# A change to a kernel

A Trainium2 kernel in Tile for eight cores. Each change is traced through the code before it is run; then its result is given, and at the end why.

## The inputs

From the reference program:

~~~python
kernel_name = 'mk_seq_postln_d1_jaxref_r4_e78b05'
~~~

The reference program's inputs, by name, type and shape, before any split over the cores:

~~~text
L0_attn_x: bfloat16 [2, 4096, 256]
L0_attn_w_q: bfloat16 [256, 256]
L0_attn_w_k: bfloat16 [256, 256]
L0_attn_w_v: bfloat16 [256, 256]
L0_attn_g_q: bfloat16 [16]
L0_attn_g_k: bfloat16 [16]
L0_attn_w_o: bfloat16 [256, 256]
L0_attn_b_o: bfloat16 [256]
L0_attn_gamma: bfloat16 [256]
L0_attn_beta: bfloat16 [256]
L0_ffn_w_gate: bfloat16 [704, 256]
L0_ffn_w_up: bfloat16 [704, 256]
L0_ffn_w_down: bfloat16 [256, 704]
~~~

## The kernel

This version passes the check below. Parts that the changes do not touch are left out, as marked.

~~~python
import concourse.bass as bass
from concourse import mybir
from contextlib import ExitStack
F = mybir.dt.float32
B = mybir.dt.bfloat16
H = mybir.dt.float16
I32 = mybir.dt.int32
ACTF = mybir.ActivationFunctionType
ALU = mybir.AluOpType
AX = mybir.AxisListType
ET = mybir.EngineType
SHARP = 15.0
THR = 0.27
NT = 32
SLACK = 0.6
WARM = 1.0
DUTY = 960.0
MAGIC = 1.5 * 2.0**22
CHUNKS = ((0, 512), (512, 384), (896, 128))
SEGS = ((0,), (1,), (2,), (3,), (4, 5), (6, 7))
class Sched:
    def __init__(self):
        self.now = 0.0
        self.free = dict(dve=0.0, pool=0.0, pe=0.0, act=0.0)
        self.pm = 0.0
        self.holder = None
        self.credit = 0.0
        self.tasks = []
        self.limit = dict(proj=2, quant=2)
    def add(self, gen, kind=None):
        t = [gen, 0.0, None, kind]
        t[2] = next(gen)
        self.tasks.append(t)
        return t
    def live(self):
        seen = {}
        for t in list(self.tasks):
            seen[t[3]] = seen.get(t[3], 0) + 1
            if seen[t[3]] <= self.limit.get(t[3], 1):
                yield t
    def blocked(self, t):
        return t[2][1] in (1, 2) and self.holder is not None
    def _issue(self, t):
        chain, flag = t[2]
# ... lines 45 to 63 left out
        except StopIteration:
            self.tasks.remove(t)
            print('DBG done', t[0].__name__, round(self.now,1), round(t[1],1), flush=True)
    def step(self, dt, pe):
        self.free["pe"] = max(self.free["pe"], self.now) + pe
        n = 0
        progress = True
        while progress and n < 6:
            progress = False
            for t in self.live():
                if self.blocked(t):
                    continue
                chain, flag = t[2]
                first = chain[0][0] if chain else None
                ready = t[1]
                if flag in (1, 2):
                    ready = max(ready, self.pm)
                if first == "pe":
                    if ready > self.free["pe"] + 0.05:
                        continue
                    if self.free["pe"] + chain[0][1] * WARM > self.now + dt + SLACK:
                        continue
                    if any(self.free[e] > self.now + 1.6 for e, _ in chain[1:]):
                        continue
                elif first is not None:
                    if ready > max(self.now, self.free[first]) + 0.2 or self.free[first] > self.now + 1.2:
                        continue
                self._issue(t)
                n += 1
                progress = True
                break
        self.now += dt
    def force(self, t):
        print('DBG force', round(self.now,1), t[0].__name__, t[0].gi_frame.f_lineno, 'ready', round(t[1],1), t[2], {k:round(v,1) for k,v in self.free.items()}, round(self.pm,1), self.holder and self.holder[0].__name__, flush=True)
        if self.blocked(t):
            t = self.holder
        self.now = max(self.now, t[1], self.pm if t[2][1] in (1, 2) else 0.0)
        self._issue(t)
    def drain(self, until=None):
        while self.tasks and (until is None or until in self.tasks):
            best = None
            for t in self.live():
                if self.blocked(t):
                    continue
                r = max(t[1], self.pm if t[2][1] in (1, 2) else 0.0, self.now)
                if best is None or r < best[0] - 1e-9:
                    best = (r, t)
            self.now = max(self.now, best[0])
            self._issue(best[1])
def input_shard_spec():
    return {"L0_attn_x": ("core_a", None, None)}
def kernel(tc, ins, outs):
    nc = tc.nc
    out = outs[0]
    V, S, G, T = nc.vector, nc.scalar, nc.gpsimd, nc.tensor
    with ExitStack() as es:
        cp = es.enter_context(tc.sbuf_pool(name="const", bufs=1))
        wk = es.enter_context(tc.sbuf_pool(name="work", bufs=2))
        mp = es.enter_context(tc.sbuf_pool(name="mod", bufs=5))
        psS = es.enter_context(tc.psum_pool(name="psS", bufs=2))
        psA = es.enter_context(tc.psum_pool(name="psA", bufs=1))
        psM = es.enter_context(tc.psum_pool(name="psM", bufs=1))
        es.enter_context(tc.manual_schedule(engines={ET.PE, ET.Activation, ET.DVE, ET.Pool, ET.SP}))
        xs = ins["L0_attn_x"][0, :, :]
        xb = cp.tile([128, NT, 256], B, name="xb", tag="big")
        wraw = cp.tile([128, 3, 2, 256], B, name="wraw")
        gam = cp.tile([128, 2], B, name="gam")
        bet = cp.tile([128, 2], B, name="bet")
        grow = cp.tile([128, 2, 16], B, name="grow")
        bo = cp.tile([128, 256], B, name="bo")
        wo = cp.tile([128, 4, 256], B, name="wo")
        wgr = cp.tile([128, 2, 6, 256], B, name="wgr", tag="s8")
        wdr = cp.tile([128, 2, 704], B, name="wdr")
        xo = cp.tile([128, 8, 256], B, name="xo")
        def load_xb(b, eng):
            eng.dma_start(out=xb[:, 4 * b : 4 * b + 4, :], in_=xs[512 * b : 512 * b + 512, :].rearrange("(p t) d -> p t d", t=4))
        def load_w(i, n, eng):
            eng.dma_start(out=wraw[:, i], in_=ins["L0_attn_w_" + n][:, :].rearrange("(k p) n -> p k n", p=128))
        pre = cp.tile([128, 1], F, name="pre")
        load_xb(0, S)
        load_w(1, "k", S)
        S.dma_start(out=bet[:], in_=ins["L0_attn_beta"][:].rearrange("(k p) -> p k", p=128))
        load_w(2, "v", S)
        nc.sync.dma_start(out=gam[:], in_=ins["L0_attn_gamma"][:].rearrange("(k p) -> p k", p=128))
        pid = nc.sync.partition_id()
        def load_xo(q0, nq, eng):
            nt = nq // 128
            eng.dma_start(
                out=xo[:, q0 // 128 : q0 // 128 + nt, :],
                in_=xs[bass.ds((pid % 4) * 1024 + q0, nq), :].rearrange("(p t) d -> p t d", t=nt),
            )
        load_xo(*CHUNKS[0], nc.sync)
        load_w(0, "q", nc.sync)
        for i, n in enumerate(("q", "k")):
            nc.sync.dma_start(out=grow[:, i, :], in_=ins["L0_attn_g_" + n][:].unsqueeze(0).to_broadcast((128, 16)))
        for b in range(1, 8):
            load_xb(b, nc.sync)
        wov = ins["L0_attn_w_o"][:, :].rearrange("(b j e d) n -> j d b e n", b=2, j=4, e=2, d=16)
        for c in CHUNKS[1:]:
            load_xo(*c, nc.sync)
        wkeep = wraw[:, 0].rearrange("p k n -> p (k n)")
        nc.sync.dma_start(out=bo[:], in_=ins["L0_attn_b_o"][:].unsqueeze(0).to_broadcast((128, 256)))
        idb = cp.tile([128, 128], B, name="idb")
        idh = cp.tile([128, 128], H, name="idh")
        idf = cp.tile([128, 128], F, name="idf")
        bm = cp.tile([128, 8], F, name="bm")
        mk = cp.tile([128, 2], F, name="mk")
        gamf = cp.tile([128, 2], F, name="gamf")
        wqk = cp.tile([128, 2, 2, 256], B, name="wqk")
        betb = cp.tile([128, 2, 128], B, name="betb")
        bias = cp.tile([128, 2, 256], B, name="bias")
        Gk = cp.tile([128, 8], H, name="Gk")
        Gq = cp.tile([128, 2, 4, 32], H, name="Gq")
        Vp = cp.tile([128, NT, 2, 144], B, name="Vp")
# ... lines 178 to 180 left out
        G.affine_select(out=idf[:], in_=idf[:], compare_op=ALU.not_equal, fill=1.0, base=0, pattern=[[-1, 128]], channel_multiplier=1)
        V.tensor_copy(idb[:], idf[:])
        V.tensor_copy(idh[:], idf[:])
        cb = cp.tile([128, 2, 256], F, name="cb", tag="fa")
        Cg = cp.tile([128, 2, 256], B, name="Cg")
# ... lines 186 to 194 left out
        G.affine_select(out=bm[:], in_=bm[:], compare_op=ALU.is_ge, fill=0.0, base=0, pattern=[[-16, 8]], channel_multiplier=1)
        G.affine_select(out=bm[:], in_=bm[:], compare_op=ALU.is_ge, fill=0.0, base=15, pattern=[[16, 8]], channel_multiplier=-1)
        def late_memsets():
            G.memset(Vp[:, :, :, 128:144], 0.0)
            G.memset(wo[:], 0.0)
            G.memset(wgr[64:128, :, 5, :], 0.0)
            late_loads()
        def late_loads():
            for j in range(4):
                for b in range(2):
                    nc.sync.dma_start(out=wo[32 * j : 32 * j + 16, 2 * b : 2 * b + 2, :], in_=wov[j, :, b])
            for i, n in enumerate(("gate", "up")):
                w = ins["L0_ffn_w_" + n]
                nc.sync.dma_start(out=wgr[:, i, 0:5, :], in_=w[0:640, :].rearrange("(t p) d -> p t d", p=128))
                nc.sync.dma_start(out=wgr[0:64, i, 5, :], in_=w[640:704, :])
            nc.sync.dma_start(out=wdr[:], in_=ins["L0_ffn_w_down"][:, :].rearrange("(t p) d -> p t d", p=128))
        def consts2():
            m16 = cp.tile([128, 16], F, name="m16")
            gqf = cp.tile([128, 2], F, name="gqf")
            g1 = cp.tile([128, 2, 16], F, name="g1")
            gqm = cp.tile([128, 8], F, name="gqm")
            def pool_part():
                G.tensor_scalar(gqm[:], bm[:], gqf[:, 0:1], 0.0, ALU.mult, ALU.add)
                for e in range(2):
                    src = gqm[:].rearrange("p (j e) -> p j e", e=2)[:, :, e : e + 1]
                    G.tensor_copy(Gq[:, e], src.to_broadcast((128, 4, 32)))
            return [
                lambda: V.tensor_reduce(mk[:, 0:1], bm[:].rearrange("p (j e) -> p j e", e=2)[:, :, 0], axis=AX.X, op=ALU.add),
                lambda: V.tensor_reduce(mk[:, 1:2], bm[:].rearrange("p (j e) -> p j e", e=2)[:, :, 1], axis=AX.X, op=ALU.add),
                lambda: V.tensor_reduce(m16[:], idf[:].rearrange("p (h d) -> p d h", h=8), axis=AX.X, op=ALU.add),
                lambda: V.tensor_tensor(g1[:], grow[:], m16[:].unsqueeze(1).to_broadcast((128, 2, 16)), ALU.mult),
                lambda: V.tensor_reduce(gqf[:], g1[:], axis=AX.X, op=ALU.add),
                lambda: V.tensor_scalar(Gk[:], bm[:], gqf[:, 1:2], None, ALU.mult),
                pool_part,
            ]
        kT = cp.tile([128, 2, 4096], H, name="kT")
        qm = cp.tile([128, 2, 2, 1024], H, name="qm")
        gq = cp.tile([128, 4, 1024], B, name="gq")
        wgT = cp.tile([128, 2, 2, 704], B, name="wgT")
        wdT = cp.tile([128, 6, 256], B, name="wdT")
        late = {}
        def rsqrt_ops(dst, src, n, tag):
            t1 = wk.tile([128, n], F, name="rs1", tag="rs1" + tag)
            t2 = wk.tile([128, n], F, name="rs2", tag="rs2" + tag)
            ops = [
                lambda: V.tensor_scalar(t1[:].bitcast(I32), src.bitcast(I32), 1, None, ALU.logical_shift_right),
                lambda: V.tensor_scalar(t1[:].bitcast(I32), t1[:].bitcast(I32), -1.0, float(0x5F1FFFF9), ALU.mult, ALU.add),
            ]
            for it, (c0, c1) in enumerate(((-0.703952253, 1.68191391), (-0.5, 1.5))):
                ops += [
                    lambda: V.tensor_tensor(t2[:], t1[:], t1[:], ALU.mult),
                    lambda c0=c0: V.scalar_tensor_tensor(t2[:], t2[:], c0, src, ALU.mult, ALU.mult),
                    lambda c1=c1, it=it: V.scalar_tensor_tensor(dst if it == 1 else t1[:], t2[:], c1, t1[:], ALU.add, ALU.mult),
                ]
            return ops
        def rsqrt(*a):
            for op in rsqrt_ops(*a):
                op()
        def sigma_ops(mv, n, tag, sig, fl):
            ve = wk.tile([128, n], F, name="ve", tag="ve" + tag)
            rs = wk.tile([128, n], F, name="rstd", tag="rstd" + tag)
            return (
                [lambda: V.tensor_scalar(ve[:], mv[:, :, 1], 1e-5, None, ALU.add)]
                + rsqrt_ops(rs[:], ve[:], n, "ln" + tag)
                + [lambda: V.tensor_tensor(sig, ve[:], rs[:], ALU.mult), lambda: V.tensor_scalar(fl, ve[:], 1e-24, None, ALU.mult)]
            )
        def ln_stats(src, n, tag):
            st = wk.tile([128, n, 6], F, name="st", tag="st" + tag)
            mv = wk.tile([128, n, 2], F, name="mv", tag="mv" + tag)
            for i in range(n):
                V.bn_stats(st[:, i, :], src[i])
            for i in range(n):
                V.bn_aggr(mv[:, i, :], st[:, i, :])
            return mv
        def ln_rstd(mv, n, tag):
            ve = wk.tile([128, n], F, name="ve", tag="ve" + tag)
            V.tensor_scalar(ve[:], mv[:, :, 1], 1e-5, None, ALU.add)
            rs = wk.tile([128, n], F, name="rstd", tag="rstd" + tag)
            rsqrt(rs[:], ve[:], n, "ln" + tag)
            return rs
        def quant(dst, src, ng):
            n = ng * 16
            am = wk.tile([128, ng], F, name="am", tag="am")
            sc = wk.tile([128, ng], F, name="scl", tag="scl")
            inv = wk.tile([128, ng], F, name="inv", tag="inv")
            a = wk.tile([128, n], F, name="qa", tag="qa")
            p = wk.tile([128, n], F, name="qp", tag="qp")
            g3 = lambda ap: ap.rearrange("p (g k) -> p g k", k=16)
            u = n / 960.0
            yield [("dve", 2 * u + 0.4 + ng * 0.0084)], 0
            V.tensor_reduce(am[:], g3(src), axis=AX.X, op=ALU.max, apply_absolute_value=True)
            V.tensor_scalar(sc[:], am[:], (1.0 + 2.0**-22) / 6.0, 1e-12, ALU.mult, ALU.max)
            V.reciprocal(inv[:], sc[:])
            V.tensor_tensor(g3(a[:]), g3(src), inv[:].unsqueeze(2).to_broadcast((128, ng, 16)), ALU.mult)
            yield [("dve", 2 * u + 0.3)], 0
            V.tensor_scalar(p[:].bitcast(I32), a[:].bitcast(I32), 0x7F800000, None, ALU.bitwise_and)
            V.tensor_scalar(p[:], p[:], 1.0, MAGIC, ALU.max, ALU.mult)
            V.tensor_tensor(a[:], a[:], p[:], ALU.add)
            yield [("dve", 2 * u + 0.2)], 0
            V.tensor_tensor(a[:], a[:], p[:], ALU.subtract)
            V.tensor_tensor(g3(dst), g3(a[:]), sc[:].unsqueeze(2).to_broadcast((128, ng, 16)), ALU.mult)
        done = set()
        c2 = lambda ap: ap.rearrange("p a t c -> p (a t c)")
        hd = lambda ap: ap.rearrange("p a t (h d) -> p (a t h) d", d=16)
        def transpose_in(dst, src, nt):
            for k in range(2):
                yield [("pe", 0.107 * nt + 0.05)] + ([("dve", 0.12 + 0.13 * nt)] if k else []), 3 if k else 2
                if k == 0:
                    pz = psM.tile([128, 2, 512], B, name="pz", tag="pm")
                for i in range(nt):
                    T.transpose(pz[:, k, 128 * i : 128 * i + 128], src[:, i, 128 * k : 128 * k + 128], idb[:])
            V.tensor_copy(dst[:, :, : 128 * nt], pz[:, :, : 128 * nt])
        def sigma(sf, src, nt):
            yield [("dve", 0.45 * nt)], 0
            mv = ln_stats([src[:, i, :] for i in range(nt)], nt, "p")
            yield [("dve", 2.0)], 0
            for op in sigma_ops(mv, nt, "p", sf[:, 0, :nt], sf[:, 1, :nt]):
                op()
        def norm2(kh, parts, nt):
            kb = wk.tile([128, 2, nt, 128], F, name="kb", tag="kb")
            h = (nt + 1) // 2
            for pi, (xT, sf, w, b) in enumerate(parts):
                cs = slice(128 * b, 128 * b + 128)
                for lo, hi in ((0, h), (h, nt)) if nt > 1 else ((0, 1),):
                    fin = hi == nt
                    yield [("pe", 0.214 * (hi - lo) + 0.05)] + ([("dve", 0.05 + 0.2 * nt)] if fin else []), (3 if nt > 1 else 1) if fin else 2
                    if lo == 0:
                        pk = psM.tile([128, 4, 128], F, name="pk", tag="pm")
                    for i in range(lo, hi):
                        for k in range(2):
                            T.matmul(pk[:, i, :], lhsT=xT[:, k, 128 * i : 128 * i + 128], rhs=wqk[:, w, k, cs], start=(k == 0), stop=(k == 1))
                for i in range(nt):
                    V.scalar_tensor_tensor(kb[:, pi, i, :], bias[:, w, cs], sf[:, 0, i : i + 1], pk[:, i, :], ALU.mult, ALU.add)
            sq = wk.tile([128, 2, nt, 128], F, name="sq", tag="sq", bufs=1)
            yield [("pool", 0.2 + 0.56 * nt)], 0
            G.tensor_tensor(c2(sq[:]), c2(kb[:]), c2(kb[:]), ALU.mult)
            yield from unit(kh, kb, sq, [p[1] for p in parts], nt)
        def unit(kh, kb, sq, sfs, nt):
            n2 = wk.tile([128, 64], F, name="n2", tag="n2")
            rn = wk.tile([128, 64], F, name="rn", tag="rn")
            nh = 16 * nt
            yield [("dve", 0.1 + 0.27 * nt)], 0
            V.tensor_reduce(n2[:, :nh], hd(sq[:]), axis=AX.X, op=ALU.add)
            yield [("dve", 1.9)], 0
            norm_floor(n2, sfs, nt)
            rsqrt(rn[:, :nh], n2[:, :nh], nh, "n")
            yield [("pool", 0.2 + 0.56 * nt)], 0
            G.tensor_tensor(hd(kh[:]), hd(kb[:]), rn[:, :nh].unsqueeze(2).to_broadcast((128, nh, 16)), ALU.mult)
        def norm_floor(n2, sfs, nt):
            for pi, sf in enumerate(sfs):
                v = n2[:, 8 * nt * pi : 8 * nt * pi + 8 * nt].rearrange("p (t h) -> p t h", h=8)
                V.tensor_tensor(v, v, sf[:, 1, :nt].unsqueeze(2).to_broadcast((128, nt, 8)), ALU.max)
        def put(kh, pi, nt, is_q, tok0, b):
            n = 128 * nt
            yield [("pe", 0.107 * nt + 0.05), ("dve", (0.25 + 0.28 * nt) if is_q else (0.12 + 0.07 * nt))], 1
            pt = psM.tile([128, 512], H, name="pt", tag="pm")
            for i in range(nt):
                T.transpose(pt[:, 128 * i : 128 * i + 128], kh[:, pi, i, :], idh[:])
            if is_q:
                for e in range(2):
                    V.tensor_scalar(qm[:, b, e, tok0 : tok0 + n], pt[:, :n], mk[:, e : e + 1], None, ALU.mult)
                done.add(("q", tok0, b))
            else:
                V.tensor_copy(kT[:, b, tok0 : tok0 + n], pt[:, :n])
        def vpart(xT, b, t0):
            nt = 4
            cs = slice(128 * b, 128 * b + 128)
            yield [("pe", 0.2), ("act", 0.2), ("dve", 0.1)], 1
            pg = psM.tile([128, 4, 8], F, name="pg", tag="pm")
            for i in range(nt):
                T.matmul(pg[:, i, :], lhsT=kT[:, b, 128 * (t0 + i) : 128 * (t0 + i) + 128], rhs=Gk[:], start=True, stop=True)
            gk = wk.tile([128, 4, 8], F, name="gk", tag="gk")
            S.activation(gk[:], pg[:], ACTF.Sigmoid)
            V.tensor_scalar(gk[:], gk[:], 0.75, 0.25, ALU.mult, ALU.add)
            for lo, hi in ((0, 2), (2, 4)):
                yield [("pe", 0.48)] + ([("dve", 0.68)] if lo else []), 3 if lo else 2
                if lo == 0:
                    pv = psM.tile([128, 4, 128], F, name="pv", tag="pm")
                for i in range(lo, hi):
                    for k in range(2):
                        T.matmul(pv[:, i, :], lhsT=xT[:, k, 128 * i : 128 * i + 128], rhs=wraw[:, 2, k, cs], start=(k == 0), stop=(k == 1))
            vmul(t0, b, pv, gk)
        def vmul(t0, b, pv, gk):
            V.tensor_tensor(
                Vp[:, t0 : t0 + 4, b, 0:128].rearrange("p t (h d) -> p t h d", d=16),
                pv[:].rearrange("p t (h d) -> p t h d", d=16),
                gk[:].unsqueeze(3).to_broadcast((128, 4, 8, 16)),
                ALU.mult,
            )
            done.add((t0 // 4, b))
        def projk(blk):
            src = xb[:, 4 * blk : 4 * blk + 4, :]
            xT = wk.tile([128, 2, 512], B, name="xT", tag="xT")
            yield from transpose_in(xT, src, 4)
            sf = wk.tile([128, 2, 4], F, name="sf", tag="sf")
            yield from sigma(sf, src, 4)
            kh = wk.tile([128, 2, 4, 128], H, name="kh", tag="kh")
            yield from norm2(kh, [(xT, sf, 1, 0), (xT, sf, 1, 1)], 4)
            for b in range(2):
                yield from put(kh, b, 4, False, 512 * blk, b)
                yield from vpart(xT, b, 4 * blk)
        def projq(q0, nq):
            nt = nq // 128
            src = xo[:, q0 // 128 : q0 // 128 + nt, :]
            xT = wk.tile([128, 2, 512], B, name="xT", tag="xT")
            yield from transpose_in(xT, src, nt)
            sf = wk.tile([128, 2, 4], F, name="sf", tag="sf")
            yield from sigma(sf, src, nt)
            kh = wk.tile([128, 2, nt, 128], H, name="kh", tag="kh")
            yield from norm2(kh, [(xT, sf, 0, 0), (xT, sf, 0, 1)], nt)
            for b in range(2):
                yield from put(kh, b, nt, True, q0, b)
            yield from gateq(q0, nq)
        def second(xTs, sfs, kb, sq):
            kh = wk.tile([128, 2, 4, 128], H, name="kh", tag="kh")
            yield from unit(kh, kb, sq, sfs, 4)
            yield from put(kh, 0, 4, False, 0, 1)
            yield from put(kh, 1, 4, True, 0, 1)
            yield from vpart(xTs[0], 1, 0)
        def gateq(q0, nq):
            for b in range(2):
                for e in range(2):
                    yield [("pe", 0.45), ("act", 0.5), ("dve", 0.4)], 1
                    pg = psM.tile([128, 512], F, name="pgq", tag="pm")
                    T.matmul(pg[:, :nq], lhsT=Gq[:, e].rearrange("p j d -> p (j d)"), rhs=qm[:, b, e, q0 : q0 + nq], start=True, stop=True)
                    sg = wk.tile([128, 512], F, name="sg", tag="sg")
                    S.activation(sg[:, :nq], pg[:, :nq], ACTF.Sigmoid)
                    V.tensor_scalar(gq[:, 2 * b + e, q0 : q0 + nq], sg[:, :nq], 0.75, 0.25, ALU.mult, ALU.add)
            done.add(("gq", q0))
        def startup():
            A = psS.tile([128, 3, 512], F, name="ps", tag="ps")
            Bt = psS.tile([128, 3, 512], F, name="ps", tag="ps")
            pm = psM.tile([128, 512], F, name="pm", tag="pm")
            pv = psA.tile([128, 4, 128], F, name="acc", tag="acc")
            src = [xb[:, 0:4, :], xo[:, 0:4, :]]
            xTs = [wk.tile([128, 2, 512], B, name="xT", tag="xT") for _ in range(2)]
            sfs = [wk.tile([128, 2, 4], F, name="sf", tag="sf") for _ in range(2)]
            for a in range(2):
                pz = Bt[:, a, :].bitcast(B).rearrange("p (k n) -> p k n", k=2)
                for k in range(2):
                    for i in range(4):
                        T.transpose(pz[:, k, 128 * i : 128 * i + 128], src[a][:, i, 128 * k : 128 * k + 128], idb[:])
                S.activation(xTs[a][:], pz, ACTF.Copy)
                pw = (A, Bt)[a][:, 2, :].rearrange("p (k n) -> p k n", k=2)
                for ko in range(2):
                    for k in range(2):
                        T.matmul(pw[:, ko, :], lhsT=Cg[:, k, 128 * ko : 128 * ko + 128], rhs=wraw[:, 1 - a, k, :], start=(k == 0), stop=(k == 1))
                S.activation(wqk[:, 1 - a], pw, ACTF.Copy)
            for i in (1, 0):
                for k in range(2):
# ... lines 445 to 447 left out
            st = wk.tile([128, 4, 6], F, name="st", tag="stq")
            mvq = wk.tile([128, 4, 2], F, name="mv", tag="mvq")
# ... lines 450 to 458 left out
            diag = wk.tile([128, 8, 128], B, name="diag", tag="z", bufs=1)
# ... lines 460 to 471 left out
            sq = wk.tile([128, 2, 4, 128], F, name="sq", tag="sq", bufs=1)
            kh = wk.tile([128, 2, 4, 128], H, name="kh", tag="kh")
            n2 = wk.tile([128, 64], F, name="n2", tag="n2")
            rn = wk.tile([128, 64], F, name="rn", tag="rn")
            for a in range(2):
                w = 1 - a
                pk = A[:, a, :].rearrange("p (t c) -> p t c", c=128)
                for i in range(4):
                    for k in range(2):
                        T.matmul(pk[:, i, :], lhsT=xTs[a][:, k, 128 * i : 128 * i + 128], rhs=wqk[:, w, k, 0:128], start=(i == 0 and k == 0), stop=False)
            for a in range(2):
                w = 1 - a
                pk = A[:, a, :].rearrange("p (t c) -> p t c", c=128)
                for i in range(4):
                    T.matmul(pk[:, i, :], lhsT=diag[:, 4 * a + i, :], rhs=bias[:, w, 0:128], start=False, stop=(i == 3))
                S.activation(sq[:, a], pk, ACTF.Square)
                V.tensor_reduce(n2[:, 32 * a : 32 * a + 32], sq[:, a].rearrange("p t (h d) -> p (t h) d", d=16), axis=AX.X, op=ALU.add)
            norm_floor(n2, sfs, 4)
            rsqrt(rn[:], n2[:], 64, "n")
            kb2 = wk.tile([128, 2, 4, 128], F, name="kb", tag="kb")
            sq2 = wk.tile([128, 2, 4, 128], F, name="kb", tag="kb")
            for a in range(2):
                w = 1 - a
                pk = Bt[:, a, :].rearrange("p (t c) -> p t c", c=128)
                for i in range(4):
                    for k in range(2):
# ... lines 498 to 500 left out
                S.activation(sq2[:, a], pk, ACTF.Square)
                S.activation(kb2[:, a], pk, ACTF.Copy)
            for i in range(4):
                for k in range(2):
                    T.matmul(pv[:, i, :], lhsT=xTs[0][:, k, 128 * i : 128 * i + 128], rhs=wraw[:, 2, k, 0:128], start=(k == 0), stop=(k == 1))
            for a in range(2):
                V.tensor_tensor(
                    kh[:, a].rearrange("p t (h d) -> p (t h) d", d=16),
                    A[:, a, :].rearrange("p (h d) -> p h d", d=16),
                    rn[:, 32 * a : 32 * a + 32].unsqueeze(2).to_broadcast((128, 32, 16)),
                    ALU.mult,
                )
            for a in range(2):
                pt = (A, Bt)[a][:, 2, :].bitcast(H)
                for i in range(4):
                    T.transpose(pt[:, 128 * i : 128 * i + 128], kh[:, a, i, :], idh[:])
                if a == 0:
                    S.activation(kT[:, 0, 0:512], pt[:, 0:512], ACTF.Copy)
# ... lines 519 to 521 left out
            pg = psM.tile([128, 4, 8], F, name="pg", tag="pm")
            for i in range(4):
                T.matmul(pg[:, i, :], lhsT=kT[:, 0, 128 * i : 128 * i + 128], rhs=Gk[:], start=True, stop=True)
            gk = wk.tile([128, 4, 8], F, name="gk", tag="gk")
            S.activation(gk[:], pg[:], ACTF.Sigmoid)
            V.tensor_scalar(gk[:], gk[:], 0.75, 0.25, ALU.mult, ALU.add)
            vmul(0, 0, pv, gk)
            done.add(("q", 0, 0))
            return xTs, sfs, kb2, sq2
        def weight_prep():
            wgq = cp.tile([128, 2, 6, 256], B, name="wgq", tag="s6")
            for i in range(2):
                for t in range(0, 6, 2):
                    yield from quant(wgq[:, i, t : t + 2, :].rearrange("p t d -> p (t d)"), wgr[:, i, t : t + 2, :].rearrange("p t d -> p (t d)"), 32)
                for k in range(2):
                    yield [("pe", 0.7), ("dve", 0.6)], 1
                    pw = psM.tile([128, 768], B, name="pw", tag="pm")
                    for t in range(6):
                        T.transpose(pw[:, 128 * t : 128 * t + 128], wgq[:, i, t, 128 * k : 128 * k + 128], idb[:])
                    V.tensor_copy(wgT[:, i, k, :], pw[:, 0:704])
            wdq = cp.tile([128, 2, 704], B, name="wdq")
            for t in range(2):
                yield from quant(wdq[:, t, 0:352], wdr[:, t, 0:352], 22)
                yield from quant(wdq[:, t, 352:704], wdr[:, t, 352:704], 22)
            for t in range(2):
                yield [("pe", 0.7), ("dve", 0.8)], 1
                pw = psM.tile([128, 6, 128], B, name="pw2", tag="pm")
                for i in range(6):
                    r = 128 if i < 5 else 64
                    T.transpose(pw[0:r, i, :], wdq[:, t, 128 * i : 128 * i + r], idb[:])
                V.tensor_copy(wdT[:, 0:5, 128 * t : 128 * t + 128], pw[:, 0:5, :])
                V.tensor_copy(wdT[0:64, 5, 128 * t : 128 * t + 128], pw[0:64, 5, :])
        def ffn_tile(fz, q0, ti, yo, yi):
            for lo in (0, 2):
                yield [("pe", 0.48)] + ([("dve", 0.95)] if lo else []), 3 if lo else 2
                if lo == 0:
                    po = psM.tile([128, 256], F, name="po", tag="pm")
                for g in (lo, lo + 1):
                    T.matmul(po[:], lhsT=fz[:, g, 128 * ti : 128 * ti + 128], rhs=wo[:, g, :], start=(g == 0), stop=(g == 3))
            y = wk.tile([128, 256], F, name="y", tag="y")
# ... lines 562 to 565 left out
            x1 = wk.tile([128, 256], F, name="x1", tag="x1")
            V.tensor_scalar(x1[:], y[:], mv[:, 0, 0:1], rs[:, 0:1], ALU.subtract, ALU.mult)
            xq = wk.tile([128, 256], B, name="xq", tag="xq")
            yield from quant(xq[:], x1[:], 16)
            yield [("pe", 0.25), ("dve", 0.3)], 1
            px = psM.tile([128, 2, 128], B, name="pxq", tag="pm")
            for k in range(2):
                T.transpose(px[:, k, :], xq[:, 128 * k : 128 * k + 128], idb[:])
            xqT = wk.tile([128, 2, 128], B, name="xqT", tag="xqT")
            V.tensor_copy(xqT[:], px[:])
            h = wk.tile([128, 704], F, name="h", tag="h")
            for hf in range(2):
                fs = slice(352 * hf, 352 * hf + 352)
                yield [("pe", 0.6), ("act", 0.4), ("dve", 0.5)], 1
                pgt = psM.tile([128, 352], F, name="pgt", tag="pm")
                for k in range(2):
                    T.matmul(pgt[:], lhsT=xqT[:, k, :], rhs=wgT[:, 0, k, fs], start=(k == 0), stop=(k == 1))
                sg = wk.tile([128, 352], F, name="sgf", tag="sgf")
# ... lines 584 to 586 left out
                put_ = psM.tile([128, 352], F, name="put", tag="pm")
# ... lines 588 to 590 left out
            hq = wk.tile([128, 704], B, name="hq", tag="hq")
# ... lines 592 to 595 left out
            ph = psM.tile([128, 6, 128], B, name="ph", tag="pm")
# ... lines 597 to 599 left out
            hT = wk.tile([128, 6, 128], B, name="hT", tag="hT")
            V.tensor_copy(hT[:, 0:5, :], ph[:, 0:5, :])
            V.tensor_copy(hT[0:64, 5, :], ph[0:64, 5, :])
            for lo in (0, 2, 4):
                yield [("pe", 0.48)] + ([("dve", 0.95)] if lo == 4 else []), {0: 2, 2: 0, 4: 3}[lo]
                if lo == 0:
                    pd = psM.tile([128, 256], F, name="pd", tag="pm")
# ... lines 607 to 609 left out
            y2 = wk.tile([128, 256], F, name="y2", tag="y2")
# ... lines 611 to 618 left out
        ov = out[:, :, :].rearrange("b (s n) d -> (b s) n d", s=4)
        def make_xr():
            xr = late["xr"] = cp.tile([128, 8, 256], F, name="xr", tag="fa")
            for i in range(8):
                yield [("pool", 0.65)], 0
                G.tensor_tensor(xr[:, i, :], xo[:, i, :], bo[:], ALU.add)
        def send(yo, q0, nt):
            every = cp.tile([128, 8, nt * 256], B, name=f"ev{q0}", tag="big")
            with tc.collective(replica_groups=[list(range(8))], shared_outs=[every[:]], sems=1) as cc:
                (recv,) = cc.sems
                cc.remote_dma_broadcast_einops(every[:], yo[:].rearrange("p t d -> p (t d)"), remote_sem=recv, repeat="R p f -> S p R f")
                cc.wait_inc(recv, 16, acquire=[every[:]])
            for r in range(8):
                nc.sync.dma_start(
                    out=ov[r, q0 : q0 + 128 * nt, :].rearrange("(p t) d -> p t d", t=nt),
                    in_=every[:, r, :].rearrange("p (t d) -> p t d", d=256),
                )
        def post(fz, q0, nq):
            nt = nq // 128
            if q0 == 0:
                sc.add(make_xr(), "quant")
            yo = cp.tile([128, nt, 256], B, name=f"yo{q0}")
            late[q0] = late["nt", q0] = nt
            for ti in range(nt):
                sc.add(ffn_tile(fz, q0, ti, yo, ti), "quant")
        sc = Sched()
# ... lines 645 to 648 left out
        for b in range(1, 8):
            need[(b, 0)] = need[(b, 1)] = sc.add(projk(b), "proj")
        sc.add(gateq(*CHUNKS[0]), "gate")
        for q0, nq in CHUNKS[1:]:
            need[("q", q0, 0)] = need[("q", q0, 1)] = need[("gq", q0)] = sc.add(projq(q0, nq), "proj")
        sc.add(weight_prep(), "proj")
        quads = []
        state = dict(i=0, ready=0.0, acc=None)
        def require(key):
            while key not in done and key in need:
                assert need[key] in sc.tasks, key
                sc.force(need[key])
        def value_quad():
            q = quads[0]
            if q["last"] > state["i"] - 2 and not q.get("flush"):
                return False
            if q["first"]:
                if state["ready"] > sc.now and not q.get("flush"):
                    return False
                state["acc"] = psA.tile([128, 512], F, name="acc", tag="acc")
            acc = state["acc"]
            quads.pop(0)
            nq, b, e, ts = q["nq"], q["g"] // 2, q["g"] % 2, q["ts"]
            for u, t in enumerate(ts):
                for j in range(4):
                    m, sl = q["m"][j]
                    T.matmul(acc[32 * j : 32 * j + 32, :nq], lhsT=Vp[:, t, b, 32 * j + 16 * e : 32 * j + 16 * e + 32], rhs=m[:, sl, nq * u : nq * u + nq], start=(q["first"] and u == 0), stop=(q["end"] and u == len(ts) - 1))
            if q["end"]:
                q["evac"](acc)
                sc.free["dve"] = max(sc.free["dve"], sc.now + 1.2) + 0.65
                state["ready"] = sc.free["dve"] + 0.2
            return True
        def run(units, w):
            for q, j in units:
                require(("q", q["q0"], q["g"] // 2))
                for t in q["ts"]:
                    require((t // 4, q["g"] // 2))
            nu = len(units)
            ps = psS.tile([128, 3, 512], F, name="ps", tag="ps")
            dum = 0
            for u in range(len(units[0][0]["ts"])):
                for sl, (q, j) in enumerate(units):
                    nq, q0, b, e, t = q["nq"], q["q0"], q["g"] // 2, q["g"] % 2, q["ts"][u]
                    T.matmul(ps[:, sl, nq * u : nq * u + nq], lhsT=kT[32 * j : 32 * j + 32, b, 128 * t : 128 * t + 128], rhs=qm[32 * j : 32 * j + 32, b, e, q0 : q0 + nq], start=True, stop=True)
            m = mp.tile([128, 3, 512], B, name="m", tag="m")
            S.activation(m[:, :nu, :w], ps[:, :nu, :w], ACTF.Sigmoid, bias=-2.0 * SHARP * THR, scale=2.0 * SHARP)
            for sl, (q, j) in enumerate(units):
                q["m"].append((m, sl))
                q["last"] = state["i"]
                if j == 3:
                    quads.append(q)
            pe = 0.11 + w / 1200.0
            sc.credit += nu * w / 4 + 512 * dum
            for _ in range(2):
                if quads and value_quad():
                    pe += 0.11 + w / 1200.0
                    sc.credit += w
                else:
                    break
            state["i"] += 1
            dt = 0.052 + nu * w / 1200.0
            sc.credit = min(sc.credit - DUTY * dt, 700.0)
            sc.step(dt, pe)
        for ci, (q0, nq) in enumerate(CHUNKS):
            fz = cp.tile([128, 4, nq], B, name=f"fz{q0}", tag=("fz0", "s6", "fz2")[ci])
            per = 512 // nq if nq <= 256 else 1
            if ci == 0:
                fa = cp.tile([128, 4, 512], F, name="fa", tag="fa")
                parts = [[4 * b + i for b in bl for i in range(4)] for bl in SEGS]
            else:
                parts = [list(range(NT))]
            def evac(acc, g, first, final, ci=ci, q0=q0, nq=nq, fz=fz):
                if ci == 0:
                    if first:
# ... lines 723 to 734 left out
            for pi, tl in enumerate(parts):
                for g in range(4):
                    for s0 in range(0, len(tl), per):
                        q = dict(q0=q0, nq=nq, g=g, ts=tl[s0 : s0 + per], m=[], first=s0 == 0, end=s0 + per >= len(tl))
                        q["evac"] = lambda acc, g=g, f=pi == 0, l=pi == len(parts) - 1, ev=evac: ev(acc, g, f, l)
                        for j in range(4):
                            units.append((q, j))
                            if len(units) == 3:
                                run(units, nq * per)
                                units = []
            if units:
                run(units, nq * per)
        print('DBG stream end', sc.now, [(t[3], t[0].__name__, round(t[1],1)) for t in sc.tasks], flush=True)
        while quads:
            quads[0]["flush"] = True
            value_quad()
        sc.drain()
~~~

## The check

Each version is built for the chip and then run in the instruction-level simulator with its race detector on. The run must end, and the outputs must be finite and agree with the reference within bounds. A version can fail by a data race, a semaphore race, a deadlock, NaN or inf, wrong values, a read of memory that it has not written, or a refusal by the build. The simulator fills memory that was never written with NaN and refuses most reads of bytes that still belong to an earlier tile. Tile gives a tile its slot at its first write; tiles of one tag take their slots in the order in which the code first writes them, while other ready work may be reordered; a deadlock over slots is found when the kernel is built.

## Change 1, to the kernel above

~~~diff
--- before.py
+++ after.py
@@ -35,6 +35,8 @@
     def live(self):
         seen = {}
         for t in list(self.tasks):
+            if t[3] == "quant" and self.hold in self.tasks or t[3] == "wprep" and "proj" in seen:
+                continue
             seen[t[3]] = seen.get(t[3], 0) + 1
             if seen[t[3]] <= self.limit.get(t[3], 1):
                 yield t
@@ -63,7 +65,6 @@
             t[2] = next(t[0])
         except StopIteration:
             self.tasks.remove(t)
-            print('DBG done', t[0].__name__, round(self.now,1), round(t[1],1), flush=True)
     def step(self, dt, pe):
         self.free["pe"] = max(self.free["pe"], self.now) + pe
         n = 0
@@ -94,7 +95,6 @@
                 break
         self.now += dt
     def force(self, t):
-        print('DBG force', round(self.now,1), t[0].__name__, t[0].gi_frame.f_lineno, 'ready', round(t[1],1), t[2], {k:round(v,1) for k,v in self.free.items()}, round(self.pm,1), self.holder and self.holder[0].__name__, flush=True)
         if self.blocked(t):
             t = self.holder
         self.now = max(self.now, t[1], self.pm if t[2][1] in (1, 2) else 0.0)
@@ -126,42 +126,52 @@
         es.enter_context(tc.manual_schedule(engines={ET.PE, ET.Activation, ET.DVE, ET.Pool, ET.SP}))
         xs = ins["L0_attn_x"][0, :, :]
         xb = cp.tile([128, NT, 256], B, name="xb", tag="big")
+        xTh = [cp.tile([128, 2, 2048], B, name=f"xT{i}", tag=f"xT{i}") for i in range(2)]
+        xo = cp.tile([128, 8, 256], B, name="xo")
+        xoT = cp.tile([128, 2, 1024], B, name="xoT")
         wraw = cp.tile([128, 3, 2, 256], B, name="wraw")
         gam = cp.tile([128, 2], B, name="gam")
         bet = cp.tile([128, 2], B, name="bet")
         grow = cp.tile([128, 2, 16], B, name="grow")
         bo = cp.tile([128, 256], B, name="bo")
         wo = cp.tile([128, 4, 256], B, name="wo")
-        wgr = cp.tile([128, 2, 6, 256], B, name="wgr", tag="s8")
-        wdr = cp.tile([128, 2, 704], B, name="wdr")
-        xo = cp.tile([128, 8, 256], B, name="xo")
+        pre = cp.tile([128, 1], F, name="pre")
         def load_xb(b, eng):
-            eng.dma_start(out=xb[:, 4 * b : 4 * b + 4, :], in_=xs[512 * b : 512 * b + 512, :].rearrange("(p t) d -> p t d", t=4))
+            rows = xs[512 * b : 512 * b + 512, :]
+            eng.dma_start(out=xb[:, 4 * b : 4 * b + 4, :], in_=rows.rearrange("(t p) d -> p t d", p=128))
+        def load_xT(b, eng):
+            for k in range(2):
+                o = 512 * (b % 4)
+                eng.dma_start_transpose(out=xTh[b // 4][:, k, o : o + 512], in_=xs[512 * b : 512 * b + 512, 128 * k : 128 * k + 128])
+        def xT(b):
+            return xTh[b // 4][:, :, 512 * (b % 4) : 512 * (b % 4) + 512]
         def load_w(i, n, eng):
             eng.dma_start(out=wraw[:, i], in_=ins["L0_attn_w_" + n][:, :].rearrange("(k p) n -> p k n", p=128))
-        pre = cp.tile([128, 1], F, name="pre")
+        def load_xo(q0, nq, eng):
+            rows = xs[bass.ds((pid % 4) * 1024 + q0, nq), :]
+            eng.dma_start(out=xo[:, q0 // 128 : (q0 + nq) // 128, :], in_=rows.rearrange("(t p) d -> p t d", p=128))
+        def load_xoT(q0, nq, eng):
+            for k in range(2):
+                eng.dma_start_transpose(out=xoT[:, k, q0 : q0 + nq], in_=xs[bass.ds((pid % 4) * 1024 + q0, nq), 128 * k : 128 * k + 128])
+        G.dma_start(out=gam[:], in_=ins["L0_attn_gamma"][:].rearrange("(k p) -> p k", p=128))
+        G.dma_start(out=bet[:], in_=ins["L0_attn_beta"][:].rearrange("(k p) -> p k", p=128))
         load_xb(0, S)
         load_w(1, "k", S)
-        S.dma_start(out=bet[:], in_=ins["L0_attn_beta"][:].rearrange("(k p) -> p k", p=128))
-        load_w(2, "v", S)
-        nc.sync.dma_start(out=gam[:], in_=ins["L0_attn_gamma"][:].rearrange("(k p) -> p k", p=128))
+        load_xT(0, S)
         pid = nc.sync.partition_id()
-        def load_xo(q0, nq, eng):
-            nt = nq // 128
-            eng.dma_start(
-                out=xo[:, q0 // 128 : q0 // 128 + nt, :],
-                in_=xs[bass.ds((pid % 4) * 1024 + q0, nq), :].rearrange("(p t) d -> p t d", t=nt),
-            )
         load_xo(*CHUNKS[0], nc.sync)
         load_w(0, "q", nc.sync)
+        load_xoT(*CHUNKS[0], nc.sync)
+        load_w(2, "v", nc.sync)
         for i, n in enumerate(("q", "k")):
             nc.sync.dma_start(out=grow[:, i, :], in_=ins["L0_attn_g_" + n][:].unsqueeze(0).to_broadcast((128, 16)))
         for b in range(1, 8):
             load_xb(b, nc.sync)
+            load_xT(b, nc.sync)
         wov = ins["L0_attn_w_o"][:, :].rearrange("(b j e d) n -> j d b e n", b=2, j=4, e=2, d=16)
         for c in CHUNKS[1:]:
             load_xo(*c, nc.sync)
-        wkeep = wraw[:, 0].rearrange("p k n -> p (k n)")
+            load_xoT(*c, nc.sync)
         nc.sync.dma_start(out=bo[:], in_=ins["L0_attn_b_o"][:].unsqueeze(0).to_broadcast((128, 256)))
         idb = cp.tile([128, 128], B, name="idb")
         idh = cp.tile([128, 128], H, name="idh")
@@ -197,17 +207,9 @@
         def late_memsets():
             G.memset(Vp[:, :, :, 128:144], 0.0)
             G.memset(wo[:], 0.0)
-            G.memset(wgr[64:128, :, 5, :], 0.0)
-            late_loads()
-        def late_loads():
             for j in range(4):
                 for b in range(2):
                     nc.sync.dma_start(out=wo[32 * j : 32 * j + 16, 2 * b : 2 * b + 2, :], in_=wov[j, :, b])
-            for i, n in enumerate(("gate", "up")):
-                w = ins["L0_ffn_w_" + n]
-                nc.sync.dma_start(out=wgr[:, i, 0:5, :], in_=w[0:640, :].rearrange("(t p) d -> p t d", p=128))
-                nc.sync.dma_start(out=wgr[0:64, i, 5, :], in_=w[640:704, :])
-            nc.sync.dma_start(out=wdr[:], in_=ins["L0_ffn_w_down"][:, :].rearrange("(t p) d -> p t d", p=128))
         def consts2():
             m16 = cp.tile([128, 16], F, name="m16")
             gqf = cp.tile([128, 2], F, name="gqf")
@@ -296,14 +298,6 @@
         done = set()
         c2 = lambda ap: ap.rearrange("p a t c -> p (a t c)")
         hd = lambda ap: ap.rearrange("p a t (h d) -> p (a t h) d", d=16)
-        def transpose_in(dst, src, nt):
-            for k in range(2):
-                yield [("pe", 0.107 * nt + 0.05)] + ([("dve", 0.12 + 0.13 * nt)] if k else []), 3 if k else 2
-                if k == 0:
-                    pz = psM.tile([128, 2, 512], B, name="pz", tag="pm")
-                for i in range(nt):
-                    T.transpose(pz[:, k, 128 * i : 128 * i + 128], src[:, i, 128 * k : 128 * k + 128], idb[:])
-            V.tensor_copy(dst[:, :, : 128 * nt], pz[:, :, : 128 * nt])
         def sigma(sf, src, nt):
             yield [("dve", 0.45 * nt)], 0
             mv = ln_stats([src[:, i, :] for i in range(nt)], nt, "p")
@@ -384,24 +378,20 @@
             done.add((t0 // 4, b))
         def projk(blk):
             src = xb[:, 4 * blk : 4 * blk + 4, :]
-            xT = wk.tile([128, 2, 512], B, name="xT", tag="xT")
-            yield from transpose_in(xT, src, 4)
             sf = wk.tile([128, 2, 4], F, name="sf", tag="sf")
             yield from sigma(sf, src, 4)
             kh = wk.tile([128, 2, 4, 128], H, name="kh", tag="kh")
-            yield from norm2(kh, [(xT, sf, 1, 0), (xT, sf, 1, 1)], 4)
+            yield from norm2(kh, [(xT(blk), sf, 1, 0), (xT(blk), sf, 1, 1)], 4)
             for b in range(2):
                 yield from put(kh, b, 4, False, 512 * blk, b)
-                yield from vpart(xT, b, 4 * blk)
+                yield from vpart(xT(blk), b, 4 * blk)
         def projq(q0, nq):
             nt = nq // 128
-            src = xo[:, q0 // 128 : q0 // 128 + nt, :]
-            xT = wk.tile([128, 2, 512], B, name="xT", tag="xT")
-            yield from transpose_in(xT, src, nt)
             sf = wk.tile([128, 2, 4], F, name="sf", tag="sf")
-            yield from sigma(sf, src, nt)
+            yield from sigma(sf, xo[:, q0 // 128 : q0 // 128 + nt, :], nt)
             kh = wk.tile([128, 2, nt, 128], H, name="kh", tag="kh")
-            yield from norm2(kh, [(xT, sf, 0, 0), (xT, sf, 0, 1)], nt)
+            x_ = xoT[:, :, q0 : q0 + nq]
+            yield from norm2(kh, [(x_, sf, 0, 0), (x_, sf, 0, 1)], nt)
             for b in range(2):
                 yield from put(kh, b, nt, True, q0, b)
             yield from gateq(q0, nq)
@@ -427,14 +417,9 @@
             pm = psM.tile([128, 512], F, name="pm", tag="pm")
             pv = psA.tile([128, 4, 128], F, name="acc", tag="acc")
             src = [xb[:, 0:4, :], xo[:, 0:4, :]]
-            xTs = [wk.tile([128, 2, 512], B, name="xT", tag="xT") for _ in range(2)]
+            xTs = [xT(0), xoT[:, :, 0:512]]
             sfs = [wk.tile([128, 2, 4], F, name="sf", tag="sf") for _ in range(2)]
             for a in range(2):
-                pz = Bt[:, a, :].bitcast(B).rearrange("p (k n) -> p k n", k=2)
-                for k in range(2):
-                    for i in range(4):
-                        T.transpose(pz[:, k, 128 * i : 128 * i + 128], src[a][:, i, 128 * k : 128 * k + 128], idb[:])
-                S.activation(xTs[a][:], pz, ACTF.Copy)
                 pw = (A, Bt)[a][:, 2, :].rearrange("p (k n) -> p k n", k=2)
                 for ko in range(2):
                     for k in range(2):
@@ -473,21 +458,39 @@
             kh = wk.tile([128, 2, 4, 128], H, name="kh", tag="kh")
             n2 = wk.tile([128, 64], F, name="n2", tag="n2")
             rn = wk.tile([128, 64], F, name="rn", tag="rn")
+            nops = []
             for a in range(2):
                 w = 1 - a
                 pk = A[:, a, :].rearrange("p (t c) -> p t c", c=128)
                 for i in range(4):
                     for k in range(2):
                         T.matmul(pk[:, i, :], lhsT=xTs[a][:, k, 128 * i : 128 * i + 128], rhs=wqk[:, w, k, 0:128], start=(i == 0 and k == 0), stop=False)
-            for a in range(2):
-                w = 1 - a
-                pk = A[:, a, :].rearrange("p (t c) -> p t c", c=128)
                 for i in range(4):
                     T.matmul(pk[:, i, :], lhsT=diag[:, 4 * a + i, :], rhs=bias[:, w, 0:128], start=False, stop=(i == 3))
                 S.activation(sq[:, a], pk, ACTF.Square)
-                V.tensor_reduce(n2[:, 32 * a : 32 * a + 32], sq[:, a].rearrange("p t (h d) -> p (t h) d", d=16), axis=AX.X, op=ALU.add)
-            norm_floor(n2, sfs, 4)
-            rsqrt(rn[:], n2[:], 64, "n")
+                cs = slice(32 * a, 32 * a + 32)
+                nops.append(
+                    [
+                        lambda a=a, cs=cs: V.tensor_reduce(n2[:, cs], sq[:, a].rearrange("p t (h d) -> p (t h) d", d=16), axis=AX.X, op=ALU.add),
+                        lambda a=a, cs=cs: norm_floor(n2[:, cs], [sfs[a]], 4),
+                    ]
+                    + rsqrt_ops(rn[:, cs], n2[:, cs], 32, f"n{a}")
+                    + [
+                        lambda a=a, cs=cs: V.tensor_tensor(
+                            kh[:, a].rearrange("p t (h d) -> p (t h) d", d=16),
+                            A[:, a, :].rearrange("p (h d) -> p h d", d=16),
+                            rn[:, cs].unsqueeze(2).to_broadcast((128, 32, 16)),
+                            ALU.mult,
+                        )
+                    ]
+                )
+            for op in nops[0][:7]:
+                op()
+            nops[0] = nops[0][7:]
+            while nops[0] or nops[1]:
+                for o in nops:
+                    if o:
+                        o.pop(0)()
             kb2 = wk.tile([128, 2, 4, 128], F, name="kb", tag="kb")
             sq2 = wk.tile([128, 2, 4, 128], F, name="kb", tag="kb")
             for a in range(2):
@@ -503,13 +506,6 @@
             for i in range(4):
                 for k in range(2):
                     T.matmul(pv[:, i, :], lhsT=xTs[0][:, k, 128 * i : 128 * i + 128], rhs=wraw[:, 2, k, 0:128], start=(k == 0), stop=(k == 1))
-            for a in range(2):
-                V.tensor_tensor(
-                    kh[:, a].rearrange("p t (h d) -> p (t h) d", d=16),
-                    A[:, a, :].rearrange("p (h d) -> p h d", d=16),
-                    rn[:, 32 * a : 32 * a + 32].unsqueeze(2).to_broadcast((128, 32, 16)),
-                    ALU.mult,
-                )
             for a in range(2):
                 pt = (A, Bt)[a][:, 2, :].bitcast(H)
                 for i in range(4):
@@ -529,6 +525,16 @@
             done.add(("q", 0, 0))
             return xTs, sfs, kb2, sq2
         def weight_prep():
+            yield [], 0
+            wgr = cp.tile([128, 2, 6, 256], B, name="wgr", tag="xT0")
+            wd2 = cp.tile([128, 2, 2, 704], B, name="wd2", tag="xT1")
+            wdr, wdq = wd2[:, 0], wd2[:, 1]
+            G.memset(wgr[64:128, :, 5, :], 0.0)
+            for i, n in enumerate(("gate", "up")):
+                w = ins["L0_ffn_w_" + n]
+                nc.sync.dma_start(out=wgr[:, i, 0:5, :], in_=w[0:640, :].rearrange("(t p) d -> p t d", p=128))
+                nc.sync.dma_start(out=wgr[0:64, i, 5, :], in_=w[640:704, :])
+            nc.sync.dma_start(out=wdr, in_=ins["L0_ffn_w_down"][:, :].rearrange("(t p) d -> p t d", p=128))
             wgq = cp.tile([128, 2, 6, 256], B, name="wgq", tag="s6")
             for i in range(2):
                 for t in range(0, 6, 2):
@@ -539,7 +545,6 @@
                     for t in range(6):
                         T.transpose(pw[:, 128 * t : 128 * t + 128], wgq[:, i, t, 128 * k : 128 * k + 128], idb[:])
                     V.tensor_copy(wgT[:, i, k, :], pw[:, 0:704])
-            wdq = cp.tile([128, 2, 704], B, name="wdq")
             for t in range(2):
                 yield from quant(wdq[:, t, 0:352], wdr[:, t, 0:352], 22)
                 yield from quant(wdq[:, t, 352:704], wdr[:, t, 352:704], 22)
@@ -630,7 +635,7 @@
                 cc.wait_inc(recv, 16, acquire=[every[:]])
             for r in range(8):
                 nc.sync.dma_start(
-                    out=ov[r, q0 : q0 + 128 * nt, :].rearrange("(p t) d -> p t d", t=nt),
+                    out=ov[r, q0 : q0 + 128 * nt, :].rearrange("(t p) d -> p t d", p=128),
                     in_=every[:, r, :].rearrange("p (t d) -> p t d", d=256),
                 )
         def post(fz, q0, nq):
@@ -651,7 +656,8 @@
         sc.add(gateq(*CHUNKS[0]), "gate")
         for q0, nq in CHUNKS[1:]:
             need[("q", q0, 0)] = need[("q", q0, 1)] = need[("gq", q0)] = sc.add(projq(q0, nq), "proj")
-        sc.add(weight_prep(), "proj")
+        late["w"] = sc.add(weight_prep(), "wprep")
+        sc.hold = late["w"]
         quads = []
         state = dict(i=0, ready=0.0, acc=None)
         def require(key):
@@ -744,7 +750,6 @@
                                 units = []
             if units:
                 run(units, nq * per)
-        print('DBG stream end', sc.now, [(t[3], t[0].__name__, round(t[1],1)) for t in sc.tasks], flush=True)
         while quads:
             quads[0]["flush"] = True
             value_quad()
~~~

### Trace

1. Hunks in order.
 - `live()`: skips "quant" while `self.hold` is queued, and "wprep" while any "proj" precedes it. Debug prints go.
 - Loads: new `xTh` (tags `xT0`, `xT1`), `xoT`, `load_xT` and `load_xoT`; row order becomes `(t p)`; gam and bet move to Pool; `wkeep`, `wgr` and `wdr` leave.
 - `late_memsets` keeps only Vp and wo.
 - `transpose_in` and the `xT` work tile go; `projk`, `projq` and `startup` read the new tiles.
 - Startup normalisation is split per `a` (tags `rs1n0`, `rs2n0`, `rs1n1`, `rs2n1`), and the `kh` multiply moves up.
 - `weight_prep` allocates `wgr` in `xT0` and `wd2` in `xT1`, and loads them itself.
 - Store order becomes `(t p)`; `weight_prep` is added as "wprep", and `sc.hold` is set.

2. Token order. Does every consumer agree? `xb[p, 4b+i]` is now row 512b+128i+p. `xTh` column 512(b%4)+128i+p is that same row, transposed. For b=0, i=0, p=5 both give row 5; for b=5, i=2, p=7 both give 2823, the latter in `xT1` column 512+263; for b=7, i=3, p=127 both give 4095. So `sf[:, 0, i]` matches the partitions of `pk[:, i, :]`. Queries agree too: `xo[:, q0//128+t]` and `xoT[:, k, q0+128t+p]`. The residual uses `xo[:, i]`, and the store of `every` also uses `(t p)`. Values agree.

3. Operands of the transposes. In `load_xT` the source is 512 rows by 128 columns, the destination `[128, 512]` in SBUF. `xs` already went into the bf16 `xb` over a scalar or sync queue, and casts belong to GpSimd DMAs, so `xs` is 2-byte. Per the Trainium skill (DMA), a transpose wants HWDGE, 2-byte data, an SBUF destination and a partition count that is a multiple of 16. The issuers are S and `nc.sync`; byte offsets such as 1024·(b%4) are multiples of 32. `load_xoT` takes the same `bass.ds((pid % 4) * 1024 + q0, nq)` as `load_xo`, after `pid` is defined; the column step is unit. The skill does not say how a register offset combines with a transpose, so some uncertainty stays.

4. Two streams. `load_xT(0, S)` is on ACT and `load_xoT` on SP. The DMA page says transposes in flight on two streams corrupt each other. Tile serializes transposes across descriptor streams and also keeps them from collectives. All transposes are traced before startup, and `send` comes much later.

5. Names. `xT` is now a function; `norm2` has a loop variable and `vpart` a parameter of that name, and `projk` no longer assigns it, so the closure resolves. `second` passes `xTs[0]`, an access pattern that takes the same indexing. `wkeep` has no printed use. `pre` is still created before its place in the left-out lines.

6. Startup PSUM. Removed transposes wrote Bt banks 0 and 1; the later Bt matmuls have left-out start flags (498-500), so no guess is made there. For A, bank a receives `start=(i == 0 and k == 0)`, then seven matmuls with `start=False`, then four diag matmuls, each a=0 group in bank 0 and a=1 in bank 1. First_mm clears only its own bank, so the groups do not disturb each other. Square and the `kh` multiply read bank a afterwards, and bank tracking orders engines. `pw` sits in bank 2 and is consumed before `pt` reuses it.

7. The op lists. Each has reduce, floor, eight rsqrt ops and multiply: 11. `nops[0][:7]` runs reduce, floor, shift, scale and three of the first iteration; 4 remain. The loop then alternates 4 and 11. Tags `n0` and `n1` separate t1 and t2; `n2` and `rn` halves are disjoint (0:32, 32:64). `norm_floor(n2[:, cs], [sfs[a]], 4)` uses pi=0, columns 0 to 32 of the slice. The loop lambdas bind `a` and `cs`. `kh[:, a]` is written before its transpose.

8. Does `wgr` take `xT0` while a reader is unissued? `wprep` is last in the task list, and `seen` contains "proj" while any such task lives, so `yield [], 0` is passed only after projk 1 to 7 and both projq are gone. `second` also reads `xTs[0]`; its `add` is left out (645-648), and its kind is not shown. `limit` names only proj and quant, and it is early work. Sizes: `wgr` 6144 and `wd2` 5632 both fit 8192. The memset covers partitions 64:128 of t=5, DMAs the rest; `wdr` is filled completely; `wdq` halves are written by `quant` before transposes.

9. Does deferral deadlock tag `s6`? `wgq` must come before `fz384`, whose readers (ffn_tile) are now held behind `weight_prep`. Chunk 0 has about 171 runs of 1.33, about 228 µs; chunk 1's first evac comes about 43 µs later, near 270. One projk costs about 11 of DVE, seven about 76, `second` plus projq perhaps 30. Two at a time, proj should end well before 200; `wgq` needs about 30 more. The margin looks comfortable, resting on modelled times.

10. Scheduler stalls. `hold` is set before any printed force or run. In `drain` with only quant and wprep left, wprep is yielded; when it ends, `hold` leaves `tasks` and quant resumes. Empty `chain` gives `first = None` in `step`; `_issue` is left out.

11. Space, per partition.
 - const: 16384 (xb) + 16384 (xTh) + 8192 (xo, xoT) + 3072 + 2560 + 160 + 1024 + 96 + 3584 + 544 + 18432 (Vp) + 9216 + 256 + 16384 (kT) + 16384 + 8704 + 4096 + 6144 + 1024 + 4096 = 136736.
 - mod: 5·3072 = 15360.
 - work: about 58816, the new rsqrt tags (1024) included.
 - Sum about 210912 against about 208 KiB (SBUF page). About 2 KiB is spare, with a few tiles possibly hidden. Growth is 20480 + 1024 − 15872 = 5632. It fits on the printed tiles, narrowly.

12. Weighing. No printed line yields a certain fault. The riskiest new access is `wgr` over `xTh[0]`; `t[3] == "wprep" and "proj" in seen` closes it for projk. Residual risks are space, the register-offset transpose and the `s6` timing. The forecast is that it should pass.

Verdict before the run: it passes the check (chance of passing: 71 in 100).

### Result

The version passed the check.

## Why change 1 passed

A near version deadlocked:

~~~text
concourse.bass_interp.DeadlockException: Deadlock detected!
Tile scl_3758 (needed by I-3769, InstTensorScalarPtr from kernel.py::288) is waiting for a slot of tag 'scl' (without tag= or offset=, a tile's tag is its name) of pool 'work' (bufs=2); all of that tag's slots are held by scl_3399, scl_3677.
If the tiles on a line above must be live at the same time, raise bufs= for their tag or give some of them another tag.
Core 0, ins I-3770, InstReciprocal from kernel.py::289 deadlocked waiting for instruction I-3769, InstTensorScalarPtr from kernel.py::288 to complete in instruction I-3770
[cut]
~~~

From that version to this one:

~~~diff
--- before.py
+++ after.py
@@ -36,4 +36,6 @@
         seen = {}
         for t in list(self.tasks):
+            if t[3] == "quant" and self.hold in self.tasks or t[3] == "wprep" and "proj" in seen:
+                continue
             seen[t[3]] = seen.get(t[3], 0) + 1
             if seen[t[3]] <= self.limit.get(t[3], 1):
@@ -64,5 +66,4 @@
         except StopIteration:
             self.tasks.remove(t)
-            print('DBG done', t[0].__name__, round(self.now,1), round(t[1],1), flush=True)
     def step(self, dt, pe):
         self.free["pe"] = max(self.free["pe"], self.now) + pe
@@ -95,5 +96,4 @@
         self.now += dt
     def force(self, t):
-        print('DBG force', round(self.now,1), t[0].__name__, t[0].gi_frame.f_lineno, 'ready', round(t[1],1), t[2], {k:round(v,1) for k,v in self.free.items()}, round(self.pm,1), self.holder and self.holder[0].__name__, flush=True)
         if self.blocked(t):
             t = self.holder
@@ -636,5 +636,5 @@
             for r in range(8):
                 nc.sync.dma_start(
-                    out=ov[r, q0 : q0 + 128 * nt, :].rearrange("(p t) d -> p t d", t=nt),
+                    out=ov[r, q0 : q0 + 128 * nt, :].rearrange("(t p) d -> p t d", p=128),
                     in_=every[:, r, :].rearrange("p (t d) -> p t d", d=256),
                 )
@@ -657,5 +657,6 @@
         for q0, nq in CHUNKS[1:]:
             need[("q", q0, 0)] = need[("q", q0, 1)] = need[("gq", q0)] = sc.add(projq(q0, nq), "proj")
-        sc.add(weight_prep(), "proj")
+        late["w"] = sc.add(weight_prep(), "wprep")
+        sc.hold = late["w"]
         quads = []
         state = dict(i=0, ready=0.0, acc=None)
@@ -750,5 +751,4 @@
             if units:
                 run(units, nq * per)
-        print('DBG stream end', sc.now, [(t[3], t[0].__name__, round(t[1],1)) for t in sc.tasks], flush=True)
         while quads:
             quads[0]["flush"] = True
~~~

The place most likely to break is tag `scl` of pool `work`, which has `bufs=2`. Each `quant` writes `sc` in its first stage and reads it last in `V.tensor_tensor(g3(dst), g3(a[:]), sc...)`, two yields later. Every unfinished `quant` therefore keeps a slot, and two can be unfinished safely.

In the near version `weight_prep` was added as "proj". The limits count each kind apart, so it could run beside two "quant" tasks. That allows three interleaved `quant` bodies. The message fits: `scl_3758` finds both slots held by `scl_3399` and `scl_3677`. Under `manual_schedule` the reads that would free them likely stand later on the Vector queue, behind the waiting I-3769. Which task owned each tile is not printed.

In the changed version `sc.hold = late["w"]`, with `if t[3] == "quant" and self.hold in self.tasks`, skips every `ffn_tile` until `weight_prep` is gone. After that only two "quant" tasks are live. `live()` serves both `step` and `drain`.

The original kernel also added `weight_prep` as "proj". There, only the emitted timing likely kept it clear of two FFN tiles.

The deciding rule comes from the message and the pool's `bufs=2`: a third simultaneously live tile of that tag has no slot.

On a chip. No chip run of this version is shown, and a pass in the simulator leaves that open.

The trace in hindsight. The pass was forecast, but the trace never examined tag `scl`, where the near version broke. Step 10 came closest, with "when it ends, `hold` leaves `tasks` and quant resumes", yet it tested stalls and not the number of unfinished `quant` bodies.

Step 9 is false in "`wgq` must come before `fz384`": `CHUNKS[1]` gives q0=512, so the tile sharing tag `s6` is `fz512`. Its order argument survives the renaming.

The pass settles, for the checker, the narrow space in step 11, the transpose with a register offset in step 3 and the `s6` order in step 9. Steps 8 and 10 left the kind of `second` and `_issue` open because their lines are left out. Step 9 rested on modelled times.

To carry over. When a cooperative scheduler interleaves generators that hold a pool tile across yields, count how many can be unfinished at once over all task kinds, and compare that with `bufs`. A limit kept per kind does not bound a helper such as `quant` that two kinds share.
